# A change to a kernel

A Trainium2 kernel in raw Bass. Each change is traced through the code before it is run; then its result is given, and at the end why.

## The inputs

From the reference program:

~~~python
kernel_name = 'mk_hybrid_d1_jaxref_r4_6315c4'
~~~

The reference program's inputs, by name, type and shape:

~~~text
L0_attn_a_x: float32 [8, 1024, 256]
L0_attn_a_w_attn: float32 [256, 768]
L0_attn_a_b_attn: float32 [768]
L0_attn_a_w_proj: float32 [256, 256]
L0_attn_a_b_proj: float32 [256]
L0_attn_b_x_r: float32 [256]
L0_attn_b_x_w: float32 [256]
L0_attn_b_x_k: float32 [256]
L0_attn_b_x_v: float32 [256]
L0_attn_b_x_a: float32 [256]
L0_attn_b_x_g: float32 [256]
L0_attn_b_k_k: float32 [256]
L0_attn_b_k_a: float32 [256]
L0_attn_b_r_k: float32 [16, 16]
L0_attn_b_W_r: float32 [256, 256]
L0_attn_b_W_k: float32 [256, 256]
L0_attn_b_W_v: float32 [256, 256]
L0_attn_b_W_o: float32 [256, 256]
L0_attn_b_w_lora_a: float32 [256, 64]
L0_attn_b_w_lora_b: float32 [64, 256]
L0_attn_b_w_lora_bias: float32 [256]
L0_attn_b_a_lora_a: float32 [256, 64]
L0_attn_b_a_lora_b: float32 [64, 256]
L0_attn_b_a_lora_bias: float32 [256]
L0_attn_b_g_lora_a: float32 [256, 128]
L0_attn_b_g_lora_b: float32 [128, 256]
L0_attn_b_g_lora_bias: float32 [256]
L0_attn_b_gn_weight: float32 [256]
L0_attn_b_gn_bias: float32 [256]
L0_ffn_gate_weight: float32 [8, 256]
L0_ffn_ln_gamma: float32 [256]
L0_ffn_ln_beta: float32 [256]
L0_ffn_wi: float32 [8, 256, 1024]
L0_ffn_wo: float32 [8, 1024, 256]
L0_ffn_conf_w1: float32 [128, 256]
L0_ffn_conf_b1: float32 [128]
L0_ffn_conf_w2: float32 [1, 128]
L0_ffn_conf_b2: float32 [1]
L0_ffn_comp_w: float32 [1, 256]
L0_ffn_comp_b: float32 [1]
~~~

## The kernel

This version passes the check below. Parts that the changes do not touch are left out, as marked.

~~~python
from collections import namedtuple
from contextlib import ExitStack, contextmanager
import numpy as np
import concourse.bass as bass
from concourse import mybir
F32 = mybir.dt.float32
BF16 = mybir.dt.bfloat16
I32 = mybir.dt.int32
U32 = mybir.dt.uint32
ALU = mybir.AluOpType
ACT = mybir.ActivationFunctionType
AX = mybir.AxisListType
P = 128
# ... lines 14 to 17 left out
HEADS, D = 16, 16
GROUP = 4
# ... lines 20 to 25 left out
    def __init__(self, eng, sem, base=0):
        self.eng, self.sem, self.base, self.n = eng, sem, base, 0
    def up(self, ins):
        self.n += 1
        return ins.then_inc(self.sem, 1)
# ... lines 31 to 40 left out
    def sem(name, start=1):
        made.append(nc.alloc_semaphore(name=prefix + name))
        if start:
            nc.gpsimd.sem_inc(made[-1], start)
        return made[-1]
# ... lines 46 to 49 left out
HALF_TILES = TILES // 2
# ... lines 51 to 80 left out
def attention_plan():
# ... lines 82 to 99 left out
    for b in range(BATCH):
# ... lines 101 to 119 left out
        if b + 1 < BATCH:
# ... lines 121 to 133 left out
            for q, at in enumerate((first + 64, first + 2 * OF_GROUP + 3, first + 3 * OF_GROUP + 3, end + 1)):
                put(at, ("load_stack", (b + 1, q)))
            spread_out(end + 4, 1, quarters("project_v", b + 1))
    at = 0
    for b in range(BATCH):
        for g in range(GROUPS):
            for kt in range(TILES):
                jobs = weights(b, g, kt)
                due = values_of(b, g, kt - 1) if kt else []
                for n, job in enumerate(jobs):
                    plan.append(job)
                    if at < len(beside):
                        plan.append(beside[at])
                    plan += extra.pop(at, [])
# ... lines 148 to 153 left out
                    at += 1
                plan += due
    for at in sorted(extra):
        plan += extra[at]
# ... lines 158 to 178 left out
        self.plan, self.before, self.filled, self.emptied = plan, before, filled, emptied
# ... lines 180 to 188 left out
        for s, use in latest.items():
# ... lines 190 to 192 left out
def attention(nc, x_in, w_attn, b_attn, w_proj, b_proj, parts_dram, x_out, slots_drams):
    plan = Plan(attention_plan(), SLOT_USER, ATTENTION_RINGS)
    with ExitStack() as ctx:
        def sb(name, shape, dt=F32):
            return ctx.enter_context(nc.sbuf_tensor("at_" + name, shape, dt))
        sem = ctx.enter_context(semaphores(nc, "at_"))
# ... lines 199 to 320 left out
        def _(sp):
            def rows(ap, b, first=0, n=TILES):
                return ap[b * TILES + first:b * TILES + first + n].rearrange("n p c -> p n c")
            def load_x(b):
                if b:
                    slots.wait_read(sp, *turns("turn_x", b - 1), alone=True)
                sp.dma_start(x[:], rows(x_in, b)).then_inc(x_loaded, 16)
# ... lines 328 to 361 left out
            def clear_slots(n):
                sp.wait_ge(no_row_made, 1 + 2)
                sp.nop(nofuse=True)
                sp.dma_start(slots_drams[n].rearrange("(p r) c -> p r c", p=P),
                             no_row[:].unsqueeze(1).broadcast_to([P, KEPT // P, ROW])).then_inc(slots_cleared, 16)
            def store_out(b, half):
                slots.wait_read(sp, ("project_o", (b, 2 * half)), ("project_o", (b, 2 * half + 1)), alone=True)
                sp.dma_start(rows(x_out, b, half * HALF_TILES, HALF_TILES),
                             x_kept[:, half * HALF_TILES:(half + 1) * HALF_TILES, :]).then_inc(stored, 16)
            def load_kept(b):
# ... lines 372 to 374 left out
                sp.dma_start(x_kept[:], rows(x_in, b)).then_inc(x_kept_in, 16)
# ... lines 376 to 399 left out
        def _(pe):
            pe.wait_ge(consts, 1 + 5)
            pe.wait_ge(w_qkv_in, 1 + 16 * 2)
            for stage, what, s, use in plan.jobs:
# ... lines 404 to 429 left out
                elif stage == "maxima":
# ... lines 431 to 436 left out
                    if diagonal:
                        pe.matmul(by_head[:, :, (tiles - 1) * P:tiles * P], ident_bf[:],
                                  mask_q[:].unsqueeze(1).broadcast_to([P, n, P]), start=True, stop=True)
# ... lines 440 to 508 left out
        def _(act):
            act.wait_ge(w_qkv_in, 1 + 16 * 2)
            act.activation(bias_qk[:, 0:KC], bias_qk[:, 0:KC], ACT.Copy, scale=D ** -0.5).then_inc(bias_ready, 1)
            act.wait_ge(bias_ready, 1 + 1)
            for stage, what, s, use in plan.jobs:
# ... lines 514 to 516 left out
                elif stage == "copy_out":
# ... lines 518 to 525 left out
                    act.activation(out_t[:, half * BANK:(half + 1) * BANK], values[:, half * BANK:(half + 1) * BANK],
                                   ACT.Copy).then_inc(out_t_ready[half], 1)
# ... lines 528 to 531 left out
                if stage in ("turn_x", "turn_o"):
                    b, c, half = what
                    dst = turned if stage == "turn_x" else turned_o
                    act.activation(dst[:, c, half * BANK:(half + 1) * BANK], ps[:], ACT.Copy)\
                       .then_inc(emptied[s], 1)
                elif stage == "project_qk":
# ... lines 538 to 541 left out
                    act.activation(qk[:, k, half * BANK:(half + 1) * BANK], ps[:], ACT.Identity,
                                   bias=bias_qk[:, oc:oc + 1], scale=D ** -0.5 if oc < KC else 1.0)\
                       .then_inc(emptied[s], 1)
                    slots.wait_read(act, (stage, what))
                    act.activation(parts[:, k, 0, half * BANK:(half + 1) * BANK],
                                   qk[:, k, half * BANK:(half + 1) * BANK], ACT.Copy).then_inc(qk_ready, 1)
                elif stage == "turn_max":
                    b, g = what
                    act.wait_ge(max_stacked, 1 + (b * GROUPS + g) * 16)
                    act.activation(max_rows[:], ps[:].bitcast(BF16)[0:3 * GROUP, 0:T], ACT.Copy)\
                       .then_inc(emptied[s], 1)
                elif stage == "weights":
                    b, h, n, kt, half, tiles = what
                    at = (h // GROUP) * TILES + kt
                    if (stage, what) == weights(b, h // GROUP, kt)[0]:
                        act.wait_ge(prob_used, 1 + max(b * GROUPS * TILES + at - 1, 0))
                    first = (at * GROUP + h % GROUP) % NPROB
# ... lines 559 to 563 left out
        def _(dve):
# ... lines 565 to 567 left out
            for stage, what, s, use in plan.jobs:
# ... lines 569 to 620 left out
                if stage == "project_v":
# ... lines 622 to 627 left out
                    dve.tensor_tensor(v_rows[:, 2 * quarter:2 * quarter + 2, :, 0:D],
                                      ps[:].rearrange("p (n h d) -> p n h d", n=2, d=D),
                                      bias_v[:].rearrange("p (h d) -> p h d", d=D).unsqueeze(1)
                                      .broadcast_to([P, 2, HEADS, D]), ALU.add).then_inc(emptied[s], 1)
# ... lines 632 to 636 left out
                elif stage == "turn_out":
# ... lines 638 to 641 left out
                    dve.tensor_tensor(
# ... lines 643 to 645 left out
                        inv_sum[:, tiles_of, :].unsqueeze(3).broadcast_to([P, HALF_TILES, GROUP, D]),
# ... lines 647 to 656 left out
ST = CAPACITY // P
ROW = C + 2
# ... lines 659 to 662 left out
def route_alone(nc, x_in, shared, sb, psum, sem):
    ident, gamma_c, beta_c, gate_w, gamma, beta, slots_dram, x_out, consts, load_weights = shared
    with ExitStack() as ctx:
# ... lines 666 to 679 left out
        scale = [sb(f"scale{j}", [P, 2, TILES], ctx=ctx) for j in range(2)]
# ... lines 681 to 687 left out
        earlier = sb("earlier", [P, EXPERTS], ctx=ctx)
        earlier_bf = sb("earlier_bf", [P, EXPERTS], BF16, ctx=ctx)
        mine = sb("mine", [P, TILES, EXPERTS], ctx=ctx)
        before = sb("before", [P, P], BF16, ctx=ctx)
# ... lines 692 to 702 left out
        ps_turn = [psum(ctx, f"turn{k}", [P, T]) for k in range(KC)]
        ps_gate = [psum(ctx, f"ps_gate{j}", [P, TILES, EXPERTS]) for j in range(2)]
        ps_rank = psum(ctx, "ps_rank", [P, TILES, EXPERTS])
        ps_bias = psum(ctx, "ps_bias", [P, EXPERTS])
        x_loaded = [sem(f"x_loaded{j}") for j in range(XBUFS)]
        loaded = sem("loaded")
        chain = sem("chain")
# ... lines 710 to 793 left out
        def _(pe):
            def count(b):
                pe.wait_ge(onehot_ready, 1 + b + 1)
                pe.matmul(ps_rank[:], before[:], onehot[:], start=True, stop=False)
                for t in range(TILES - 1):
                    later = TILES - 1 - t
                    pe.matmul(ps_rank[:, t + 1:, :], ones[:],
                              onehot[:, t:t + 1, :].broadcast_to([P, later, EXPERTS]), start=False, stop=False)
                pe.matmul(ps_rank[:], ones[:], earlier_bf[:].unsqueeze(1).broadcast_to([P, TILES, EXPERTS]),
# ... lines 803 to 830 left out
        def _(act):
# ... lines 832 to 836 left out
            for b in range(BATCH):
# ... lines 838 to 844 left out
                for t in range(TILES):
                    last = act.activation(base[j][:, t, :], src[:, t, :], ACT.Identity,
                                          bias=shift[j][:, t:t + 1], scale=base_scale[j][:, t:t + 1])
# ... lines 848 to 851 left out
                for k in range(KC):
                    act.wait_ge(turn_ready, 1 + b * KC + k + 1)
                    act.activation(turned[:, k, :], ps_turn[k][:], ACT.Copy).then_inc(turned_ready, 1)
            weigh(BATCH - 1)
        @block.vector
        def _(dve):
            own = Tally(dve, chain)
            wide = [P, TILES, EXPERTS]
            def normalise(b):
# ... lines 861 to 878 left out
                own.link(dve.reciprocal(scale[j][:], std[:]))
                own.up(dve.tensor_scalar(base_scale[j][:], scale[j][:, 0, :], 1.0, None, ALU.add))
                dve.scalar_tensor_tensor(out=shift[j][:], in0=scale[j][:, 0, :], scalar=-1.0,
# ... lines 882 to 885 left out
                for t in range(TILES):
                    last = dve.tensor_scalar(tok[b % TBUFS][:, t, 0:C], src[:, t, :], mean_var[:, t, 0:1],
                                             scale[j][:, 1, t:t + 1], ALU.subtract, ALU.mult)
                last.then_inc(tok_ready, 1)
            def choose(b):
# ... lines 891 to 894 left out
                dve.tensor_tensor(logits[:], ps_gate[j][:],
                                  gate_bias[:].unsqueeze(1).broadcast_to(wide), ALU.add).then_inc(logits_ready, 1)
                dve.wait_ge(logits_ready, 1 + b + 1)
                own.link(dve.tensor_reduce(tops[:], logits[:], AX.X, ALU.max))
                tops_wide = tops[:].unsqueeze(2).broadcast_to(wide)
                dve.tensor_tensor(work[:], logits[:], tops_wide, ALU.subtract).then_inc(shifted, 1)
                own.link(dve.tensor_tensor(mine[:], logits[:], tops_wide, ALU.is_equal))
                own.link(dve.tensor_tensor(mine[:], mine[:], order[:].unsqueeze(1).broadcast_to(wide), ALU.mult))
# ... lines 903 to 909 left out
                dve.tensor_tensor(onehot[:], mine[:], first[:].unsqueeze(2).broadcast_to(wide), ALU.is_equal)\
# ... lines 911 to 932 left out
            for k in range(KC):
                own.up(dve.tensor_scalar(gate_scaled[:, k, :], gate[:, k, :], gamma_c[:, k:k + 1], None, ALU.mult))
                last = dve.tensor_copy(beta_rep[:, k, :], beta_c[:, k:k + 1].broadcast_to([P, P]))
# ... lines 936 to 965 left out
def finish_and_route(nc, x_in, feed, shared, sb, psum, sem):
    ident, gamma_c, beta_c, gate_w, gamma, beta, slots_dram, x_out, consts, load_weights = shared
    plan = Plan(finish_plan(), FINISH_USER, dict.fromkeys(("act", "dve"), tuple(range(FINISH_SLOTS))))
    with ExitStack() as ctx:
# ... lines 970 to 990 left out
        scale = [sb(f"scale{j}", [P, 2, TILES], ctx=ctx) for j in range(2)]
# ... lines 992 to 998 left out
        earlier = sb("earlier", [P, EXPERTS], ctx=ctx)
        earlier_bf = sb("earlier_bf", [P, EXPERTS], BF16, ctx=ctx)
        mine = sb("mine", [P, TILES, EXPERTS], ctx=ctx)
        before = sb("before", [P, P], BF16, ctx=ctx)
# ... lines 1003 to 1013 left out
        slot = [psum(ctx, f"slot{s}", [P, BANK]) for s in range(FINISH_SLOTS)]
        ps_gate = psum(ctx, "ps_gate", [P, TILES, EXPERTS])
        ps_counts = psum(ctx, "ps_counts", [P, TILES + 1, EXPERTS])
# ... lines 1017 to 1024 left out
        chain = sem("chain")
# ... lines 1026 to 1052 left out
        def _(sp):
            def rows(ap, b):
                return ap[b * TILES:(b + 1) * TILES].rearrange("n p c -> p n c")
            def load_outputs(b):
                k = b % 2
                for dst, src in ((o, feed.o_in), (bonus, feed.bonus_in)):
                    sp.dma_start(dst[k][:], rows(src, b)).then_inc(in_ready[k], 16)
                sp.dma_start(og[k][:], feed.gate_in[b].rearrange("k p t -> p k t")).then_inc(in_ready[k], 16)
            def load_x(b):
                sp.dma_start(x[b % XBUFS][:], rows(x_in, b)).then_inc(x_loaded[b % XBUFS], 16)
# ... lines 1063 to 1074 left out
            for b in range(BATCH):
# ... lines 1076 to 1080 left out
                sp.dma_start(rows(x_out, b), base[b % 2][:]).then_inc(base_stored[b % 2], 16)
# ... lines 1082 to 1127 left out
        def _(pe):
            pe.wait_ge(consts, 1 + CONSTS)
            for stage, what, s, use in plan.jobs:
# ... lines 1131 to 1174 left out
                elif stage == "count":
# ... lines 1176 to 1178 left out
                    for t in range(TILES - 1):
                        later = TILES - 1 - t
                        pe.matmul(ps_rank[:, t + 1:, :], ones[:],
                                  onehot[:, t:t + 1, :].broadcast_to([P, later, EXPERTS]), start=False, stop=False)
                    pe.matmul(ps_rank, ones[:], earlier_bf[:].unsqueeze(1).broadcast_to([P, TILES, EXPERTS]),
# ... lines 1184 to 1187 left out
        def _(act):
            for stage, what, s, use in plan.jobs:
# ... lines 1190 to 1195 left out
                elif stage == "r_turn":
# ... lines 1197 to 1200 left out
                    act.activation(turned[:, c, half * BANK:(half + 1) * BANK], slot[s][:], ACT.Copy)\
# ... lines 1202 to 1205 left out
                elif stage == "affine":
# ... lines 1207 to 1211 left out
                    for t in range(TILES):
                        last = act.activation(base[j][:, t, :], x[b % XBUFS][:, t, :], ACT.Identity,
                                              bias=shift[j][:, t:t + 1], scale=base_scale[j][:, t:t + 1])
                    last.then_inc(base_ready, 1)
        @block.vector
        def _(dve):
            own = Tally(dve, chain)
            wide = [P, TILES, EXPERTS]
            weight_wide = wide_w[:].unsqueeze(1).broadcast_to([P, TILES, C])
# ... lines 1221 to 1252 left out
            def normalise(b):
# ... lines 1254 to 1257 left out
                own.link(dve.reciprocal(scale[j][:], std[:]))
                own.up(dve.tensor_scalar(base_scale[j][:], scale[j][:, 0, :], 1.0, None, ALU.add))
                dve.scalar_tensor_tensor(out=shift[j][:], in0=scale[j][:, 0, :], scalar=-1.0,
# ... lines 1261 to 1264 left out
                for t in range(TILES):
                    last = dve.tensor_scalar(tok[b % TBUFS][:, t, 0:C], x[b % XBUFS][:, t, :], mean_var[:, t, 0:1],
                                             scale[j][:, 1, t:t + 1], ALU.subtract, ALU.mult)
                last.then_inc(tok_ready, 1)
            def choose(b):
# ... lines 1270 to 1275 left out
                dve.tensor_tensor(logits[:], ps_gate[:],
                                  gate_bias[:].unsqueeze(1).broadcast_to(wide), ALU.add).then_inc(logits_ready, 1)
                dve.wait_ge(logits_ready, 1 + b + 1)
                own.link(dve.tensor_reduce(tops[:], logits[:], AX.X, ALU.max))
                tops_wide = tops[:].unsqueeze(2).broadcast_to(wide)
                dve.tensor_tensor(work[:], logits[:], tops_wide, ALU.subtract).then_inc(shifted, 1)
                own.link(dve.tensor_tensor(mine[:], logits[:], tops_wide, ALU.is_equal))
                own.link(dve.tensor_tensor(mine[:], mine[:], order[:].unsqueeze(1).broadcast_to(wide), ALU.mult))
# ... lines 1284 to 1290 left out
                dve.tensor_tensor(onehot[:], mine[:], first[:].unsqueeze(2).broadcast_to(wide), ALU.is_equal)\
# ... lines 1292 to 1311 left out
            for stage, what, s, use in plan.jobs:
                if stage == "weigh_o":
                    weigh_o(what)
                    if what == 0:
                        dve.wait_ge(loaded, 1 + 64)
                        dve.wait_ge(consts, 1 + CONSTS)
                        for k in range(KC):
                            own.up(dve.tensor_scalar(gate_scaled[:, k, :], gate[:, k, :], gamma_c[:, k:k + 1], None,
                                                     ALU.mult))
                            last = dve.tensor_copy(beta_rep[:, k, :], beta_c[:, k:k + 1].broadcast_to([P, P]))
# ... lines 1322 to 1335 left out
def mixture(nc, n, x_in, gate_w, gamma, beta, w_in, w_out, slots_dram, x_out, feed=None):
    with ExitStack() as outer:
        def sb(name, shape, dt=F32, ctx=outer):
            return ctx.enter_context(nc.sbuf_tensor(f"f{n}_{name}", shape, dt))
        def psum(ctx, name, shape, dt=F32):
            return ctx.enter_context(nc.psum_tensor(f"f{n}_{name}", shape, dt))
        sem = outer.enter_context(semaphores(nc, f"f{n}_"))
# ... lines 1343 to 1357 left out
        if feed is not None:
            finish_and_route(nc, x_in, feed, shared, sb, psum, sem)
        else:
            route_alone(nc, x_in, shared, sb, psum, sem)
        with ExitStack() as ctx:
            rows = [sb(f"rows{k}", [P, ST, ROW], ctx=ctx) for k in range(2)]
# ... lines 1364 to 1366 left out
            ps_cols = psum(ctx, "ps_cols", [P, KC * CAPACITY])
            ps_hid = [psum(ctx, f"ps_hid{k}", [P, 2 * CAPACITY]) for k in range(2)]
            ps_res = psum(ctx, "ps_res", [P, ST * C])
# ... lines 1370 to 1388 left out
            def _(sp):
                def load_rows(e, k):
                    sp.dma_start(rows[k][:], slot_rows(e)).then_inc(rows_in[k], 16)
# ... lines 1392 to 1402 left out
            def _(pool):
# ... lines 1404 to 1406 left out
                def token_of(k, s):
                    return bass.IndirectOffsetOnAxis(ap=rows[k][:, s, TOKEN_COL:TOKEN_COL + 1].bitcast(U32), axis=0)
# ... lines 1409 to 1444 left out
            def _(dve):
# ... lines 1446 to 1451 left out
                def part(turn, last_turn):
                    for k in range(2):
# ... lines 1454 to 1456 left out
                        for s in range(ST):
                            if s % 2 == 0:
                                dve.wait_ge(res_made[k], 1 + turn * 2 + s // 2 + 1)
                            last = dve.scalar_tensor_tensor(
                                out=result[k][:, s, :], in0=ps_res[:, s * C:(s + 1) * C],
                                scalar=rows[k][:, s, WEIGHT_COL:WEIGHT_COL + 1], in1=result[k][:, s, :],
# ... lines 1463 to 1470 left out
            def _(pe):
                def turn_rows(e, turn, k):
                    pe.wait_ge(rows_in[k], 1 + (turn + 1) * 16)
                    pe.wait_ge(cols_ready, 1 + e)
                    for c in range(KC):
                        for s in range(ST):
                            last = pe.transpose(ps_cols[:, c * CAPACITY + s * P:c * CAPACITY + (s + 1) * P],
                                                rows[k][:, s, c * P:(c + 1) * P], ident[:])
# ... lines 1479 to 1510 left out
FIELDS = 6
FA, FW, FR, FB, FK, FV = range(FIELDS)
PACK = FIELDS * D
SPAN = 16
PAIRS = SPAN // 2
STATE = D * D
RING = 4
TURN_SPANS = 4
def recurrence(nc, packed, o_out):
    with ExitStack() as ctx:
        def sb(name, shape, dt=F32):
            return ctx.enter_context(nc.sbuf_tensor("sc_" + name, shape, dt))
        def psum(name, shape):
            return ctx.enter_context(nc.psum_tensor("sc_" + name, shape, F32))
        sem = ctx.enter_context(semaphores(nc, "sc_"))
        pack = [sb(f"pack{n}", [P, SPAN, PACK]) for n in range(4)]
        outer = [sb(f"outer{n}", [P, SPAN, STATE]) for n in range(2)]
        seen = sb("seen", [P, 2 * PAIRS, STATE])
        terms = [sb(f"terms{n}", [P, SPAN, STATE]) for n in range(2)]
        dot_terms = sb("dot_terms", [P, PAIRS, 2, 2, D])
        dots = [sb(f"dots{n}", [P, PAIRS, 2, 2]) for n in range(4)]
        b_part = sb("b_part", [P, PAIRS, 2, D])
        from_v = [sb(f"from_v{n}", [P, PAIRS, D]) for n in range(4)]
        from_u = [sb(f"from_u{n}", [P, PAIRS, D]) for n in range(4)]
# ... lines 1535 to 1542 left out
        shift = [sb(f"shift{n}", [P, SPAN]) for n in range(2)]
        eps = sb("eps", [P, 1])
        ident = sb("ident", [P, P])
        rank = sb("rank", [P, 2, STATE])
        HALF = STATE // 2
        HD = D // 2
        three = [sb(f"three{n}", [P, PAIRS, 3, D]) for n in range(2)]
# ... lines 1550 to 1562 stand in the diff
        A0, L1, R0, D1, K0, A1, L0, R1, D0, K1 = range(1, OPS + 1)
        BEHIND = 5
        def counter(name, lead):
            return sem(name, start=1 + lead), 1 + lead
        chain, CHAIN = counter("chain", 4 * OPS)
# ... lines 1568 to 1570 left out
        o_made, O_MADE = counter("o_made", 4)
        o_copied, O_COPIED = counter("o_copied", 4)
        consts = sem("consts")
        packed_in = [sem(f"packed_in{n}") for n in range(4)]
        pre = sem("pre")
# ... lines 1576 to 1581 stand in the diff
        std_made = sem("std_made")
        rstd_made = sem("rstd_made")
        shift_made = sem("shift_made")
        o_normed = sem("o_normed")
        late_chain = sem("late_chain")
        firsts_copied = sem("firsts_copied")
        BY_ACT = NSPANS - 3
        nc.all_engine_barrier()
        block = ctx.enter_context(nc.Block())
        def spans(part):
            for g in range(NSPANS):
                part(g, g // TURN_SPANS, g % TURN_SPANS)
        def there(g, i, m, shift):
            if not 0 <= g + shift < NSPANS:
                return None
            return g + shift, i + (m + shift) // TURN_SPANS, (m + shift) % TURN_SPANS
        def by_pair(m):
            return pack[m % 4][:].rearrange("p (n s) f -> p n s f", s=2)
        def vectors(m, step, field):
            return by_pair(m)[:, :, step, field * D:(field + 1) * D]
        def two_vectors(m, step, field):
            return by_pair(m)[:, :, step, field * D:(field + 2) * D].rearrange("p n (f d) -> p n f d", d=D)
        @block.sync
# ... lines 1605 to 1610 stand in the diff
                                 packed[b, g * SPAN:(g + 1) * SPAN].rearrange("t h f -> h t f"))\
                      .then_inc(packed_in[m % 4], 16)
            def store(g, i, m):
                sp.wait_ge(o_normed, 1 + g + 1)
                sp.nop(nofuse=True)
# ... lines 1616 to 1621 left out
            def part(*at):
                ahead, behind = there(*at, 3), there(*at, -5)
# ... lines 1624 to 1628 left out
            for g in range(NSPANS - 5, NSPANS):
                store(g, g // TURN_SPANS, g % TURN_SPANS)
            for n in range(2):
                sp.wait_ge(o_stored[n], 1 + NSPANS // 2 * 16 * BATCH)
        @block.gpsimd
        def _(pool):
# ... lines 1635 to 1643 left out
            def dot_products(g, i, m):
                pool.wait_ge(packed_in[m % 4], 1 + (i + 1) * 16 * BATCH)
                pool.wait_ge(dots_made, 1 + g)
                for n, (step, field) in enumerate(((1, FA), (0, FR))):
                    pool.tensor_tensor(dot_terms[:, :, n, :, :], two_vectors(m, 0, FB),
                                       vectors(m, step, field).unsqueeze(2).broadcast_to(pairwise), ALU.mult)\
# ... lines 1650 to 1655 left out
                pool.tensor_tensor(dots[m % 4][:].rearrange("p n x y -> p (n x y)").unsqueeze(2),
                                   of_dots[:, :, 0:1], of_dots[:, :, 1:2], ALU.add).then_inc(dots_made, 1)
            def prepare_span(g, i, m):
                own = Tally(pool, pre, g * AHEAD + 2)
                pool.wait_ge(dots_made, 1 + g + 1)
                own.up(pool.tensor_tensor(two_vectors(m, 0, FB), two_vectors(m, 0, FB),
                                          vectors(m, 1, FW).unsqueeze(2).broadcast_to(pairwise), ALU.mult))
                own.up(pool.tensor_tensor(b_part[:], dots[m % 4][:, :, 0, :].unsqueeze(3).broadcast_to(pairwise),
                                          vectors(m, 1, FB).unsqueeze(2).broadcast_to(pairwise), ALU.mult))
                own.done()
                own.up(pool.tensor_tensor(two_vectors(m, 0, FB), two_vectors(m, 0, FB), b_part[:], ALU.add))
                pool.wait_ge(added_made, ADDED + (g - 1) * PAIRS * 2)
# ... lines 1668 to 1676 stand in the diff
                    shape = [P, PAIRS, D, D]
                    own.up(pool.tensor_tensor(
                        outer[m % 2][:, t, :].rearrange("p t (i j) -> p t i j", j=D),
                        pack[m % 4][:, t, FV * D:(FV + 1) * D].unsqueeze(3).broadcast_to(shape),
                        pack[m % 4][:, t, FK * D:(FK + 1) * D].unsqueeze(2).broadcast_to(shape), ALU.mult))
# ... lines 1682 to 1692 left out
            def read_states(g, i, m):
                pool.wait_ge(o_made, O_MADE + g - 1)
                made = 0
                def product(slot, pair, n, step):
                    shape = [P, n, D, D]
                    return pool.tensor_tensor(
                        terms[m % 2][:].rearrange("p (n s) (j i) -> p n s j i", s=2, j=D)[:, pair:pair + n, step],
                        seen[:, slot:slot + n, :].rearrange("p n (j i) -> p n j i", j=D),
                        vectors(m, step, FR)[:, pair:pair + n, :].unsqueeze(3).broadcast_to(shape), ALU.mult)
# ... lines 1702 to 1718 left out
            def part(*at):
                ahead, behind = there(*at, 1), there(*at, -1)
# ... lines 1721 to 1724 left out
                if at[0] >= 4:
                    shift_of(at[0] - 4)
# ... lines 1727 to 1730 left out
            read_states(NSPANS - 1, NSPANS // TURN_SPANS - 1, TURN_SPANS - 1)
        @block.vector
        def _(dve):
            dve.memset(state[:, RING - 1, :], 0.0).then_inc(chain, 1)
            square, half_square, three_halves = [P, D, D], [P, HD, D], [P, 3, HD, D]
# ... lines 1736 to 1741 left out
            def normalise_late(g):
                k = g % 2
                heads = ps_o[k][:].rearrange("p (t d) -> p t d", d=D)
                by_step = lambda ap: ap.unsqueeze(2).broadcast_to([P, SPAN, D])
# ... lines 1746 to 1748 left out
                dve.wait_ge(o_made, O_MADE + g + 1)
# ... lines 1750 to 1761 left out
            rows = [slice(0, HD), slice(HD, D)]
            part_of = [slice(0, HALF), slice(HALF, STATE)]
            def products(g, m, pair, h, up=1):
                q = g * PAIRS + pair
                old = state[:, (m * PAIRS + pair - 1) % RING, :].rearrange("p (i j) -> p i j", j=D)
                dve.wait_ge(chain, CHAIN + 1 + max(0, q * OPS + D1 if h else (q - 1) * OPS + D0))
                dve.tensor_tensor(prod[:, h].rearrange("p v (i j) -> p v i j", j=D),
                                  old[:, rows[h], :].unsqueeze(1).broadcast_to(three_halves),
                                  three[g % 2][:, pair, :, :].unsqueeze(2).broadcast_to(three_halves),
# ... lines 1771 to 1783 stand in the diff
                q = g * PAIRS + pair
                dve.wait_ge(chain, CHAIN + 1 + (q * OPS + L0 if h == 0 else (q + 1) * OPS + L1))
                dve.wait_ge(added_made, ADDED + 2 * q + h + 1)
                dve.tensor_tensor(state[:, (m * PAIRS + pair) % RING, part_of[h]], added[h][:, 0:HALF],
                                  rank[:, 1, part_of[h]], ALU.add).then_inc(chain, up)
            def before(g, i, m, pair):
                if pair:
                    return g, m, pair - 1
                return (g - 1, (m - 1) % TURN_SPANS, PAIRS - 1) if g else None
            def part(g, i, m):
                for pair in range(PAIRS):
                    last = before(g, i, m, pair)
# ... lines 1796 to 1801 stand in the diff
                        sums_of(g, m, pair, 0)
                        new_state(*last, 1)
                    else:
                        products(g, m, pair, 0, L1)
                        sums_of(g, m, pair, 0, D1 - L1)
                    rank_one(g, m, pair, 0, 0)
                    products(g, m, pair, 1)
                    rank_one(g, m, pair, 0, 1)
                    sums_of(g, m, pair, 1)
                    if pair % 2 == 0:
                        dve.wait_ge(copied, COPIED + g * COPIES + pair // 2 - 1)
                    new_state(g, m, pair, 0)
# ... lines 1814 to 1825 stand in the diff
            new_state(*end, 1, D1 - L1)
            dve.wait_ge(chain, CHAIN + 1 + NSPANS * PAIRS * OPS + D1)
            dve.memset(rank[:], 0.0).then_inc(chain, A1 - D1)
            invert(BY_ACT - 1)
            for g in range(BY_ACT, NSPANS):
                normalise_late(g)
        @block.scalar
        def _(act):
            def bring(g, i, m, n):
# ... lines 1835 to 1837 left out
                act.wait_ge(chain, CHAIN + 1 + (g * PAIRS + pair + 2) * OPS + A1)
                slot, to = (m * PAIRS + pair) % RING, m % 2 * PAIRS + pair
                act.activation(seen[:, to:to + 2, :].rearrange("p n (j i) -> p n i j", j=D),
                               state[:, slot:slot + 2, :].rearrange("p n (i j) -> p n i j", j=D), ACT.Copy)\
                   .then_inc(copied, 1)
            def copy_firsts(g, i, m):
# ... lines 1844 to 1849 stand in the diff
                act.wait_ge(mean_made, g)
                act.wait_ge(o_made, O_MADE + g + 1)
                by_step = ps_o[k][:].rearrange("p (t d) -> p t d", d=D)
                for t in range(SPAN):
                    last = act.activation(o_buf[k][:, t, :], by_step[:, t, :], ACT.Copy,
                                          accum_out=sums[k][:, t:t + 1])
                last.then_inc(o_copied, 1)
            def square(g):
# ... lines 1858 to 1862 left out
                act.activation(minus_mean[k][:], sums[k][:], ACT.Copy, scale=-1.0 / D).then_inc(mean_made, 1)
# ... lines 1864 to 1868 left out
            def root(g):
# ... lines 1870 to 1872 left out
                act.activation(std[k][:], variance[k][:], ACT.Sqrt, scale=1.0 / D, bias=eps[:, 0:1])\
                   .then_inc(std_made, 1)
            def normalise(g):
# ... lines 1876 to 1878 left out
                for t in range(SPAN):
                    last = act.activation(o_norm[k][:, t, :], o_buf[k][:, t, :], ACT.Identity,
                                          bias=shift[k][:, t:t + 1], scale=rstd[k][:, t:t + 1])
                last.then_inc(o_normed, 1)
            act.wait_ge(consts, 1 + 4)
            copy_firsts(0, 0, 0)
            def part(*at):
# ... lines 1886 to 1895 stand in the diff
                        square(g - 3)
                    elif n == 2 and of_means:
                        root(g - 3)
# ... lines 1899 to 1904 stand in the diff
        @block.tensor
        def _(pe):
            pe.wait_ge(consts, 1 + 4)
            def add_outers(g, i, m, n, h):
                if h == 0 and n in (0, PAIRS // 2):
                    of_halves = (1 + (0 in SUMMED_HALVES), 2 + len(SUMMED_HALVES))
                    pe.wait_ge(pre, 1 + g * AHEAD + READY + of_halves[n // (PAIRS // 2)])
                q = g * PAIRS + n
                pe.wait_ge(chain, CHAIN + 1 + max(0, q * OPS + D1 if h else (q - 1) * OPS + D0))
# ... lines 1914 to 1917 left out
            def add_decayed(g, n, h):
                pe.wait_ge(chain, CHAIN + 1 + (g * PAIRS + n) * OPS + (A1 if h else A0))
                pe.matmul(added[h][:, 0:HALF], ident[:], prod[:, h, 2], start=False, stop=False)
            def add_rank(g, n, h):
                pe.wait_ge(chain, CHAIN + 1 + (g * PAIRS + n) * OPS + (K1 if h else K0))
                pe.matmul(added[h][:, 0:HALF], ident[:], rank[:, 0, h * HALF:(h + 1) * HALF], start=False, stop=True)\
                  .then_inc(added_made, 1)
            def add_terms(g, i, m, n):
# ... lines 1926 to 1931 stand in the diff
                last = pe.matmul(ps_o[m % 2][:], ident[:], by_column[:, n], start=first, stop=last_one)
                if first:
                    first_steps = ps_o[m % 2][:].rearrange("p (n s d) -> p n s d", s=2, d=D)[:, :, 0, :]
                    pe.matmul(first_steps, ident[:], from_u[m % 4][:], start=False, stop=False)
                    pe.matmul(first_steps, ident[:], from_v[m % 4][:], start=False, stop=False)
                if last_one:
                    last.then_inc(o_made, 1)
            add_outers(0, 0, 0, 0, 0)
            def part(*at):
                ahead, behind = there(*at, 1), there(*at, -2)
                for n in range(PAIRS):
                    add_decayed(at[0], n, 0)
                    if behind:
                        add_terms(*behind, 2 * n)
                    add_rank(at[0], n, 0)
                    add_outers(*at, n, 1)
                    add_decayed(at[0], n, 1)
                    if behind:
                        add_terms(*behind, 2 * n + 1)
                    add_rank(at[0], n, 1)
                    if n + 1 < PAIRS:
                        add_outers(*at, n + 1, 0)
# ... lines 1954 to 1956 left out
            for g in range(NSPANS - 2, NSPANS):
                for n in range(2 * PAIRS):
                    add_terms(g, g // TURN_SPANS, g % TURN_SPANS, n)
# ... lines 1960 to 1967 left out
def prepare_turn(ahead):
    jobs = [("r", 0), ("mix", "v"), ("mix", "k"), ("+stats", 0), ("a_inner", 0), ("w_inner", 0), ("g_inner", 0), ("w", 0),
            ("a", 0), ("v", 0), ("+root", 0), ("k", 0), ("+affine", 0), ("key", 0), ("dots", 0), ("g", 0), ("k", 1),
            ("+mix", "r"), ("+mix", "a"), ("r", 1), ("+turn_x", 0), ("+turn_x", 1), ("w", 1), ("a", 1), ("v", 1), ("g", 1),
            ("+mix", "w"), ("key", 1), ("bonus", 0), ("bonus", 1), ("dots", 1)]
    return [job for job in jobs if ahead or job[0][0] != "+"]
def prepare(nc, x_in, mixes, k_k, k_a, r_k, weights, w_a, w_b, w_bias, a_a, a_b, a_bias, g_a, g_b, g_bias,
# ... lines 1975 to 1980 left out
    with ExitStack() as ctx:
        def sb(name, shape, dt=F32):
            return ctx.enter_context(nc.sbuf_tensor("pr_" + name, shape, dt))
        sem = ctx.enter_context(semaphores(nc, "pr_"))
# ... lines 1985 to 2019 left out
        dots = [sb(f"dots{h}", [P, HALF_TILES * HEADS]) for h in range(2)]
# ... lines 2021 to 2029 left out
        chain = sem("chain")
# ... lines 2031 to 2062 left out
        def _(sp):
# ... lines 2064 to 2078 left out
            def store(slots, b, next_x):
                if next_x is not None:
                    load_x(next_x)
                for h in range(2):
                    rows = bass.ds(b * TILES + h * HALF_TILES, HALF_TILES)
                    slots.wait_read(sp, ("v", h), alone=True)
                    sp.wait_ge(chain, 1 + b * TURN + 5 * (h + 1))
# ... lines 2086 to 2089 left out
                    sp.dma_start(packed[rows].rearrange("n p f -> p n f"),
# ... lines 2091 to 2093 left out
                for h in range(2):
                    rows = bass.ds(b * TILES + h * HALF_TILES, HALF_TILES)
                    sp.wait_ge(bonus_ready, 1 + b * 2 + h + 1)
                    sp.nop(nofuse=True)
                    sp.dma_start(bonus_out[rows].rearrange("n p c -> p n c"),
# ... lines 2099 to 2109 left out
        def _(pool):
# ... lines 2111 to 2119 left out
            r_k_wide = wide["r_k"][:].unsqueeze(1).broadcast_to([P, HALF_TILES, C])\
                .rearrange("p n (h d) -> p n h d", d=D)
            def part(slots, b, f):
                for stage, what, s, use in slots.plan.jobs:
# ... lines 2124 to 2134 left out
                    elif stage == "bonus":
# ... lines 2136 to 2138 left out
                        pool.tensor_tensor(by_head(bonus[what][:]), field(what, FV),
                                           dots[what][:].unsqueeze(2).broadcast_to([P, HALF_TILES * HEADS, D]),
# ... lines 2141 to 2208 left out
        def _(act):
            act.wait_ge(consts, 1 + 5)
            def part(slots, b, f):
                for full_stage, what, s, use in slots.plan.jobs:
# ... lines 2213 to 2219 left out
                    elif stage == "affine":
                        act.wait_ge(affine_ready, 1 + f + 1)
                        for n in range(TILES):
                            act.activation(xn[:, n, :], x[:, n, :], ACT.Identity, bias=shift[:, n:n + 1],
                                           scale=rstd[:, n:n + 1]).then_inc(xn_ready, 1)
                    elif stage == "turn_x":
                        if what == 0:
                            act.wait_ge(mix_ready, 1 + f * len(MIXES))
                        act.activation(turned[:, what, 1:T + 1], ps[:], ACT.Copy).then_inc(emptied[s], 1)
                    elif stage == "r":
                        act.wait_ge(rr_ready, RR_FIRST + (b - 1) * 4 + 2 * what + 1)
                        act.activation(r_rows[what][:], ps[:], ACT.Copy).then_inc(emptied[s], 1)
                    elif stage == "v":
# ... lines 2233 to 2235 left out
                        act.activation(field(what, FW), by_head(z["w"][what][:]), ACT.Copy, scale=float(np.exp(-0.5)))\
                           .then_inc(w_packed, 1)
                        act.activation(field(what, FR), by_head(r_rows[what][:]), ACT.Copy).then_inc(r_packed, 1)
                        act.activation(field(what, FV), by_head(ps[:]), ACT.Copy).then_inc(emptied[s], 1)
# ... lines 2240 to 2243 left out
                    elif stage == "k":
                        act.wait_ge(pack_stored[what], 1 + b * 16)
                        act.activation(field(what, FK), by_head(ps[:]), ACT.Copy).then_inc(emptied[s], 1)
                    elif stage == "turn_w":
                        act.activation(big_r_turned[:].rearrange("p n c -> p (n c)"), ps[:, 0:KC * C], ACT.Copy)\
                           .then_inc(emptied[s], 1)
                    elif stage == "fold":
                        act.activation(r_to_g[:].rearrange("p k g -> p (k g)"), ps[:, 0:KC * RG], ACT.Copy)\
                           .then_inc(emptied[s], 1)
                    elif stage in ("w_inner", "a_inner", "g_inner"):
                        m = stage[0]
                        width = inner_a[m].shape[2]
                        act.activation(inner[m][0:width, :], ps[0:width, :],
                                       {"w": ACT.Tanh, "a": ACT.Copy, "g": ACT.Sigmoid}[m]).then_inc(emptied[s], 1)
# ... lines 2258 to 2260 left out
                    elif stage == "a":
                        if b:
                            act.wait_ge(chain, 1 + (b - 1) * TURN + 5 * (what + 1))
# ... lines 2264 to 2271 left out
        def _(dve):
            dve.wait_ge(consts, 1 + 5)
            wide_of = {m: wide[m][:].unsqueeze(1).broadcast_to([P, HALF_TILES, C]) for m in wide}
# ... lines 2275 to 2287 left out
            def part(slots, b, f):
                own = Tally(dve, chain, 0 if b is None else b * TURN)
                in_start = Tally(dve, start_chain, 0 if f is None else f * START)
                for full_stage, what, s, use in slots.plan.jobs:
# ... lines 2292 to 2321 left out
                    elif stage == "key":
# ... lines 2323 to 2341 left out
                        own.link(dve.tensor_tensor(field(what, FA), by_head(kk[:]),
                                                   norm[:].unsqueeze(2).broadcast_to([P, HALF_TILES * HEADS, D]),
# ... lines 2344 to 2346 left out
                    elif stage == "dots":
                        dve.wait_ge(rr_ready, RR_FIRST + b * 4 + 2 * what + 2)
                        dve.wait_ge(bonus_ready, 1 + b * 2)
                        dve.tensor_reduce(dots[what][:], by_head(rr[what][:]), AX.X, ALU.add).then_inc(dots_ready, 1)
# ... lines 2351 to 2394 left out
~~~

## The check

Each version is built for the chip and then run in the instruction-level simulator with its race detector on. The run must end, and the outputs must be finite and agree with the reference within bounds. A version can fail by a data race, a semaphore race, a deadlock, NaN or inf, wrong values, a read of memory that it has not written, or a refusal by the build. The simulator fills memory that was never written with NaN and refuses most reads of bytes that still belong to an earlier tile.

## Change 1, to the kernel above

~~~diff
--- before.py
+++ after.py
@@ -1550,13 +1550,13 @@
         prod = sb("prod", [P, 2, 3, HALF])
         state = psum("state", [P, RING, STATE])
         u_rows = psum("u", [P, 2 * STATE])
-        u = u_rows[:, 0:STATE].rearrange("p (n s d) -> p n s d", s=2, d=D)
+        u = [u_rows[:, k * STATE:(k + 1) * STATE].rearrange("p (n s d) -> p n s d", s=2, d=D) for k in range(2)]
         added = [psum(f"added{h}", [P, 2 * STATE]) for h in range(2)]
         ps_o = [psum(f"ps_o{n}", [P, SPAN * D]) for n in range(2)]
         NSPANS = T // SPAN
         COPIES = PAIRS // 2
         OPS = 10
-        READY = 8
+        READY = 7
         SUMMED = (1, 3)
         SUMMED_HALVES = ()
         AHEAD = READY + 2 + len(SUMMED_HALVES)
@@ -1576,6 +1576,7 @@
         dots_made = sem("dots_made")
         folded = sem("folded")
         from_u_made = sem("from_u_made")
+        from_v_made = sem("from_v_made")
         o_stored = [sem(f"o_stored{n}") for n in range(2)]
         mean_made = sem("mean_made")
         squares_made = sem("squares_made")
@@ -1605,6 +1606,8 @@
         def _(sp):
             def load(g, i, m):
                 sp.wait_ge(times, TIMES + (g - 3) * BEHIND)
+                if g >= 4:
+                    sp.wait_ge(from_v_made, 1 + g - 3)
                 sp.nop(nofuse=True)
                 for b in range(BATCH):
                     sp.dma_start(pack[m % 4][b * HEADS:(b + 1) * HEADS, :, :],
@@ -1668,9 +1671,6 @@
                 own.up(pool.tensor_tensor(three[g % 2][:, :, 1:3, :], two_vectors(m, 1, FA),
                                           vectors(m, 0, FW).unsqueeze(2).broadcast_to(pairwise), ALU.mult))
                 own.up(pool.tensor_tensor(vectors(m, 0, FR), vectors(m, 0, FR), vectors(m, 0, FW), ALU.mult))
-                pool.wait_ge(o_made, O_MADE + g - 3)
-                own.up(pool.tensor_tensor(from_v[m % 4][:], vectors(m, 0, FV),
-                                          dots[m % 4][:, :, 1, 1:2].broadcast_to([P, PAIRS, D]), ALU.mult))
                 own.done()
                 for half in range(2):
                     t = slice(half * PAIRS, (half + 1) * PAIRS)
@@ -1771,13 +1771,13 @@
                                   ALU.mult).then_inc(chain, up)
             def sums_of(g, m, pair, h, up=1):
                 dve.wait_ge(chain, CHAIN + 1 + (g * PAIRS + pair) * OPS + (A1 if h else A0))
-                dve.tensor_reduce(u[:, pair, :, rows[h]],
+                dve.tensor_reduce(u[g % 2][:, pair, :, rows[h]],
                                   prod[:, h, 0:2].rearrange("p s (i j) -> p s i j", j=D),
                                   AX.X, ALU.add).then_inc(chain, up)
             def rank_one(g, m, pair, h, step, up=1):
                 dve.wait_ge(chain, CHAIN + 1 + (g * PAIRS + pair) * OPS + (R1 if h else R0))
                 dve.tensor_tensor(rank[:, step, part_of[h]].rearrange("p (i j) -> p i j", j=D),
-                                  u[:, pair, step, rows[h]].unsqueeze(2).broadcast_to(half_square),
+                                  u[g % 2][:, pair, step, rows[h]].unsqueeze(2).broadcast_to(half_square),
                                   vectors(m, step, FB)[:, pair, :].unsqueeze(1).broadcast_to(half_square),
                                   ALU.mult).then_inc(chain, up)
             def new_state(g, m, pair, h, up=1):
@@ -1796,6 +1796,7 @@
                     if pair == 0:
                         dve.wait_ge(pre, 1 + g * AHEAD + READY)
                         dve.wait_ge(firsts_copied, 1 + g + 1)
+                        dve.wait_ge(from_u_made, g)
                     if last:
                         products(g, m, pair, 0)
                         rank_one(*last, 1, 1)
@@ -1814,12 +1815,6 @@
                     rank_one(g, m, pair, 1, 0)
                     if pair == 1 and g >= 4:
                         invert(g - 4)
-                    if pair == PAIRS - 1:
-                        dve.wait_ge(dots_made, 1 + g + 1)
-                        dve.wait_ge(o_made, O_MADE + g - 3)
-                        dve.tensor_tensor(from_u[m % 4][:], u[:, :, 0, :],
-                                          dots[m % 4][:, :, 1, 0:1].broadcast_to([P, PAIRS, D]), ALU.mult)\
-                           .then_inc(from_u_made, 1)
             spans(part)
             end = before(NSPANS, 0, 0, 0)
             rank_one(*end, 1, 1, L1)
@@ -1844,6 +1839,19 @@
                 act.wait_ge(packed_in[m % 4], 1 + (i + 1) * 16 * BATCH)
                 act.wait_ge(added_made, ADDED + (g - 1) * PAIRS * 2)
                 act.activation(three[g % 2][:, :, 0, :], vectors(m, 0, FA), ACT.Copy).then_inc(firsts_copied, 1)
+            def make_from_v(g, i, m):
+                act.wait_ge(dots_made, 1 + g + 1)
+                act.wait_ge(o_made, O_MADE + g - 3)
+                for n in range(PAIRS):
+                    last = act.activation(from_v[m % 4][:, n, :], vectors(m, 0, FV)[:, n, :], ACT.Copy,
+                                          scale=dots[m % 4][:, n, 1, 1:2])
+                last.then_inc(from_v_made, 1)
+            def make_from_u(g, i, m):
+                act.wait_ge(chain, CHAIN + 1 + (g * PAIRS + PAIRS - 1) * OPS + R1)
+                for n in range(PAIRS):
+                    last = act.activation(from_u[m % 4][:, n, :], u[g % 2][:, n, 0, :], ACT.Copy,
+                                          scale=dots[m % 4][:, n, 1, 0:1])
+                last.then_inc(from_u_made, 1)
             def copy_o(g):
                 k = g % 2
                 act.wait_ge(o_normed, g)
@@ -1886,10 +1894,15 @@
                 g = at[0]
                 ahead = there(*at, 1)
                 of_means, of_norm = there(*at, -3), there(*at, -4)
+                last = there(*at, -1)
                 for n in range(COPIES):
                     bring(*at, n)
+                    if n == 0 and last:
+                        make_from_u(*last)
                     if n == 1 and ahead:
                         copy_firsts(*ahead)
+                    if n == 1:
+                        make_from_v(*at)
                     if n == 0 and of_means:
                         copy_o(g - 3)
                     elif n == 1 and of_means:
@@ -1899,6 +1912,7 @@
                     elif n == 3 and of_norm:
                         normalise(g - 4)
             spans(part)
+            make_from_u(NSPANS - 1, NSPANS // TURN_SPANS - 1, TURN_SPANS - 1)
             normalise(BY_ACT - 1)
             for g in range(BY_ACT, NSPANS):
                 root(g)
@@ -1926,6 +1940,7 @@
                 first, last_one = n == 0, n == 2 * PAIRS - 1
                 if first:
                     pe.wait_ge(times, TIMES + (g + 1) * BEHIND)
+                    pe.wait_ge(from_v_made, 1 + g + 1)
                     pe.wait_ge(from_u_made, 1 + g + 1)
                     pe.wait_ge(o_copied, O_COPIED + g - 1)
                 by_column = terms[m % 2][:].rearrange("p t (j i) -> p j t i", j=D)
~~~

### Trace

1. The hunks.
- `u` becomes a list of two views of `u_rows`, columns `k*STATE:(k+1)*STATE`; `READY` 8 → 7, so `AHEAD` 10 → 9.
- New semaphore `from_v_made`, start 1.
- SP `load` waits for `from_v_made >= 1 + g - 3` when g ≥ 4.
- Pool `prepare_span` loses the `o_made` wait and the `from_v` product, one `own.up` on `pre`.
- DVE `sums_of` writes and `rank_one` reads `u[g % 2]`.
- DVE at pair 0 waits for `from_u_made >= g`.
- DVE loses the `from_u` product with its waits on `dots_made` and `o_made`.
- ACT gains `make_from_v` (reads `pack`, `dots`) and `make_from_u` (reads `u[g % 2]` in PSUM and `dots`).
- ACT `part` calls `make_from_u(*last)` at n == 0 and `make_from_v(*at)` at n == 1.
- A final `make_from_u(NSPANS - 1, ...)` follows `spans(part)`.
- PE `add_terms` waits for `from_v_made >= 1 + g + 1`.

2. Layout of `u_rows`. D = 16, STATE = 256, PAIRS = 8. `u_rows` is `[P, 512]` fp32, 2048 bytes per partition. `state` is 4 × 256 × 4 = 4096 bytes, `added[0]` and `added[1]` are 2048 each, and `ps_o[0]` and `ps_o[1]` are 16 × 16 × 4 = 1024 each. The 2048-byte sizes of `u_rows` and `added[h]` match one bank each. `u[0]` is bytes 0 to 1023 and `u[1]` bytes 1024 to 2047 of that one tensor, on all 128 partitions. The allocator's code is not printed. If `u_rows` follows the 4096 bytes of `state` from a bank boundary, both halves lie in one bank.

3. The `pre` count. One `own.up` goes and `READY` drops by one. The printed ups before `own.done()` are now FB×FW, `b_part`, the add, `three` and FR, five in all. Two more come from `dot_products` or the base `+ 2` in `Tally(pool, pre, g * AHEAD + 2)`: 2 + 5 = 7 = READY. The two `outer` halves bring it to 9 = AHEAD. DVE's `1 + g * AHEAD + READY` and PE's `READY + of_halves` follow the constants, so the counts agree.

4. `make_from_v(g)`. It waits for `dots_made >= g + 2`, so `dots[m % 4]` is written, and Pool had waited for `packed_in` before that, which covers the FV field. It overwrites `from_v[m % 4]`, last read by PE in `add_terms(g - 4)`. The wait `o_made >= O_MADE + g - 3` needs g − 3 increments, spans 0 to g − 4. For g = 4 that is one increment, span 0, as required. Operands are SBUF in and out with a `[P, 1]` scale, legal on ScalarE.

5. Reuse of `pack` under `make_from_v`. `load(4)` overwrites `pack[0]` and waits for `from_v_made >= 2`, which is `make_from_v(0)` complete. In general g − 3 increments cover spans 0 to g − 4. Pool's next write of `dots[m % 4]` waits for `packed_in` of span g + 4, behind that load, so this read of `dots` is covered too.

6. `from_u` overwrite. `make_from_u(g)` has no `o_made` wait of its own. It is issued in ACT part g + 1, after `make_from_v(g)` in part g, whose wait already established that `add_terms(g - 4)` was done. That wait had passed before the later instruction issues, which closes the overwrite. The read of `dots[m % 4]` column 0 rests on the same earlier `dots_made` wait. Whether Pool's write of span g + 4 waits for this read is left open here.

7. Data order on `u`. `make_from_u(g)` waits for `chain >= CHAIN + 1 + (8g + 7) * 10 + R1`, with R1 = 8. In the order A0 = 1, L1 = 2, R0 = 3, D1 = 4, K0 = 5, A1 = 6, L0 = 7, R1 = 8, the eighth increment is `sums_of(g, m, 7, 1)`, the last write of `u[g % 2]`. DVE rewrites `u[g % 2]` in span g + 2 after `from_u_made >= g + 2`, that is g + 1 increments, spans 0 to g. Byte by byte, write, read and rewrite are ordered.

8. Does the bank stay with one engine? In the passing code only DVE touched `u_rows`. Now ACT reads it. Span 0 to 1 by hand: `make_from_u(0)` stands in ACT part 1 after `bring(1, ..., 0)`, whose wait is `chain >= CHAIN + 1 + (8 + pair + 2) * 10 + A1`. The line that sets `pair` is left out. With pair = 0 the count is 106, and with pair = −2 it is 86; either way DVE is already inside span 1. ACT then issues eight reads of `u[0][:, n, 0, :]`.

9. DVE in span 1 waits only for `from_u_made >= 1`, which the start value meets. It goes on with `sums_of(1, 1, pair, h)` writing `u[1]` and `rank_one` reading `u[1]`, and no wait names `make_from_u(0)` until span 2. The `copied` wait counts `bring` only, and through pair 4 it reaches no further than `bring` n = 0, which comes before the new reads. So after increment A1 of the pair ACT waited for, DVE runs `rank_one(g, m, pair, 0, 1)` and `sums_of(g, m, pair, 1)` on `u[1]` while ACT reads `u[0]`, with nothing ordering them. At pair 0 `rank_one(*last, 1, 1)` also reads `u[0]` itself.

10. The Trainium skill, "PSUM — Partial Sum Buffer", states that two engines on one bank and quadrant collide even at disjoint columns, ScalarE reads against VectorE reads included, and that PSUM must be guarded by bank and not by address. With both halves in one 2 KiB bank on the same partitions, step 9 is such a conflict. It recurs for every span from g = 0 to NSPANS − 2. The final call can likewise overlap `rank_one(*end, 1, 1, L1)`, a DVE read of the same half.

11. Deadlock. DVE span g + 2 needs `make_from_u(g)`, which needs no `chain` count past span g + 1. PE `add_terms(g)` runs in part g + 2 and needs `from_v_made` and `from_u_made` of span g, made in ACT parts g and g + 1. `make_from_v(g)` needs `o_made` of span g − 4, from PE part g − 2. No cycle appears in the printed waits.

12. Semaphore counts. Each new semaphore has one incrementing engine, one increment per span, and every wait value is reachable.

13. Weighing. Counts, overwrites and values close in steps 3 to 7 and 11. The fault that stays is the unordered ACT read of `u[g % 2]` against DVE's reads and writes of `u_rows`, missing a wait on every schedule and first met in ACT part 1. The open point is the placement of `u_rows`, whose size is exactly one bank. The forecast is a PSUM bank conflict reported as a race.

Verdict before the run: it fails with a data race (chance of passing: 12 in 100).

### Result

The version failed with a data race.

~~~text
PsumBankConflict: PSUM bank conflict (core 0): Activation READ(sc_u) and the earlier DVE WRITE(sc_u) both use PSUM bank 2, partitions 0-31, and nothing orders them: the earlier instruction is DVE instruction #2824 and engine Activation is only synchronized with DVE instructions through #2822.
Prior Instruction I-29005 : DVE TensorReduce wait:S[sc_chain]>=148 out=[dt.float32@sc_u_set+328:[[512, 128], [16, 2], [1, 8]]] in=[dt.float32@sc_prod_set+384:[[768, 128], [16, 16], [1, 16]]] op=AluOpType.add axis=AxisListType.X  update:S[sc_chain]++1
Current Instruction I-40750 : ACT Activation wait:S[sc_chain]>=120 out=[dt.float32@sc_from_u0_set:[[128, 128], [1, 16]]] in=[dt.float32@sc_u_set:[[512, 128], [1, 16]], 0, dt.float32@sc_dots0_set+2:[[32, 128], [1, 1]], 0] func=ActivationFunctionType.Copy 
~~~

## Trying a fix

Step 9 found this fault: Activation's wait on `sc_chain>=120` belongs to `make_from_u(0)`, reading `u[0]`; the DVE write at `sc_u_set+328` belongs to `sums_of(1, 1, 2, 1)`. Both are in bank 2, so the halves need separate banks.

~~~diff
--- before.py
+++ after.py
@@ -1551,5 +1551,6 @@
         state = psum("state", [P, RING, STATE])
         u_rows = psum("u", [P, 2 * STATE])
-        u = [u_rows[:, k * STATE:(k + 1) * STATE].rearrange("p (n s d) -> p n s d", s=2, d=D) for k in range(2)]
+        u = [half[:, 0:STATE].rearrange("p (n s d) -> p n s d", s=2, d=D)
+             for half in (u_rows, psum("u_odd", [P, 2 * STATE]))]
         added = [psum(f"added{h}", [P, 2 * STATE]) for h in range(2)]
         ps_o = [psum(f"ps_o{n}", [P, SPAN * D]) for n in range(2)]
~~~

Each `u[k]` starts its own 2048-byte tensor, so ACT and DVE meet on different banks. The same-half read in `rank_one(*last, 1, 1)` likely precedes the `bring` wait, and the last `bring` likely waits for the ending memset. Printed PSUM tensors need at most eight banks: `state` two, `u` two, `added` two, `ps_o` two. A left-out PSUM tensor or a reuse race on `dots`, hidden so far, is the remaining risk. Chance of passing: 77 in 100.

The patched version passed the check.

The run confirms that separate banks for `u[0]` and `u[1]` cure the reported conflict, and that the extra tensor fits. The race detector found no race on `dots` either. The patched version was not run on a chip. The patch adds no wait, so the ACT reads may still overlap DVE's next span; it gives up one 2 KiB bank. The forecast's two likely orders rest on `bring`'s left-out lines. No other printed place needs mending.

## Why change 1 failed

The rule is in the Trainium skill, "PSUM — Partial Sum Buffer": two engines on one bank and quadrant at the same time collide even at disjoint columns. In the printed lines of the original kernel only DVE touched `u`, in its own queue, so no other engine could meet it in that bank.

On a chip, by the skill, an overlap raises `PSUM_COLLISION` and corrupts reads (not run).

The trace in hindsight. The forecast was right; steps 9 and 10 decided it. The result settles step 13's doubt: both halves lie in bank 2. It also bears on step 8's left-out `pair`: ACT was ordered through #2822, by the printed order the `products` call that raises `chain` to 148, which fits pair = 0, count 106. With that wait, the last sentence of step 9 adds no conflict: `rank_one(*last, 1, 1)` at pair 0 makes count 82, before ACT's read, and it stands in the patched version too.

Step 10's side claim that the final call "can likewise overlap `rank_one(*end, 1, 1, L1)`" is not borne out: both stand in the patched version, and each read of that half is still in one bank. Likely `bring`'s wait orders them: if pair = 2n, `bring` n = 3 waits for count (8g + 8)×10 + A1, past that read. Step 3 rested on left-out lines.

To carry over. When a PSUM access moves to another engine and the buffer is double-buffered by columns, compute each half's bytes against the 2 KiB bank. Where two engines use halves in one bank on the same 32-partition quadrant, they need either separate banks or waits that order the engines on that bank and quadrant.
